# A change to a kernel

A Trainium2 kernel in Tile for eight cores. Each change is traced through the code before it is run; then its result is given, and at the end why.

## The inputs

From the reference program:

~~~python
kernel_name = 'mk_cond_seq_d1_seqx_r4_6c8ee7'
~~~

The reference program's inputs, by name, type and shape, before any split over the cores:

~~~text
x: bfloat16 [32, 256, 288]
cond_1152: bfloat16 [32, 288]
L0_cond_W_qkv: bfloat16 [288, 864]
L0_cond_b_qkv: bfloat16 [864]
L0_cond_W_proj: bfloat16 [288, 288]
L0_cond_b_proj: bfloat16 [288]
L0_cond_W_fc1: bfloat16 [288, 1152]
L0_cond_b_fc1: bfloat16 [1152]
L0_cond_W_fc2: bfloat16 [1152, 288]
L0_cond_b_fc2: bfloat16 [288]
L0_cond_W_ada: bfloat16 [288, 1728]
L0_cond_b_ada: bfloat16 [1728]
~~~

## The kernel

This version passes the check below. Parts that the changes do not touch are left out, as marked.

~~~python
from concourse import mybir
import concourse.bass as bass
from concourse.libnrt import ArmIdentity
from concourse.kernels.custom_comms.operand import get_peer_info
ET = mybir.EngineType
AF = mybir.ActivationFunctionType
ALU = mybir.AluOpType
BF = mybir.dt.bfloat16
F32 = mybir.dt.float32
NB = 4
C = 288
H = 16
D = 18
FF = 1152
NC_ARMS = 128
SHIFT = 40.0
RC_LO, RC_HI = 1e-30, 1e25
PIECES = [(0, 0, 1), (0, 1, 2), (1, 0, 2), (2, 0, 2), (3, 0, 1), (3, 1, 2)]
def input_shard_spec():
    sh = ("core_a", "core_b", "hbm")
    return {"x": (sh, None, None), "cond_1152": (sh, None)}
class Plan:
    LAT = 130
    FILL, COLD = 150, 5100.0
    def __init__(self, fill, busy=None, free=None):
        self.ops, self.fill = [], fill
        self.busy, self.free = dict(busy or {}), list(free or [0.0] * 8)
        self.cold = busy is not None and free is None
    def add(self, eng, dur, fn, deps, rank, take=(), give=()):
        self.ops.append((eng, dur, fn, [d for d in deps if d is not None], rank, take, give))
        return len(self.ops) - 1
    def place(self, take, t):
        free, used, units = self.free, set(), []
        for size in take:
            if size == 2:
                cand = [(max(free[2 * p], free[2 * p + 1]), p, (2 * p, 2 * p + 1)) for p in range(4)
                        if free[2 * p] is not None and free[2 * p + 1] is not None and 2 * p not in used]
            else:
                cand = [(free[k], -k if free[k ^ 1] is None else 8 - k, (k,)) for k in range(8)
                        if free[k] is not None and k not in used]
            if not cand:
                return None
            at, _, banks = min((max(f + self.LAT, t), o, u) for f, o, u in cand)
            t = max(t, at)
            used.update(banks)
            units.append(banks)
        return t, units
    def emit(self):
        ops, n = self.ops, len(self.ops)
# ... lines 50 to 53 left out
                users[d].append(i)
        ready = {i for i in range(n) if not left[i]}
        def start(i):
            eng, _, _, deps, _, take, _ = ops[i]
            t = busy.get(eng, 0.0)
            for d in deps:
                t = max(t, fin[d] + (self.LAT if ops[d][0] != eng else 0 if eng == "PE" else 60))
            return self.place(take, t) if take else (t, [])
        self.fin = fin
        order, done = [], 0
        while done < n:
            best = {}
            for i in ready:
                at = start(i)
                if at is not None:
                    key = (at[0], ops[i][4], i, at[1])
                    if ops[i][0] not in best or key < best[ops[i][0]]:
                        best[ops[i][0]] = key
            t, _, i, got = min(best.values())
            eng, dur, _, _, _, take, give = ops[i]
            if eng == "PE":
                t0 = busy.get(eng, 0.0)
                cold = self.cold and t < self.COLD
                idle = [(f, -k) for k, f in enumerate(free) if f is not None and f + self.LAT <= t0]
                if idle:
                    for _ in range(int((t - t0) / 213 if cold else (t - t0 - 100) / self.FILL)):
                        order.append((t0, len(order), None, -min(idle)[1]))
            done += 1
            fin[i] = busy[eng] = t + dur
            ready.discard(i)
            units[i] = got
# ... lines 85 to 95 left out
        for _, _, i, bank in sorted(order, key=lambda o: o[:2]):
# ... lines 97 to 103 left out
def kernel(tc, ins, outs):
    nc = tc.nc
    x, cond = ins["x"], ins["cond_1152"]
    wqkv_d, bqkv_d = ins["L0_cond_W_qkv"], ins["L0_cond_b_qkv"]
    wproj_d, bproj_d = ins["L0_cond_W_proj"], ins["L0_cond_b_proj"]
    wfc1_d, bfc1_d = ins["L0_cond_W_fc1"], ins["L0_cond_b_fc1"]
# ... lines 110 to 113 left out
    PSUM = bass.MemoryType.PSUM
    with (
        tc.tile_pool(name="const", bufs=1) as cp,
        tc.tile_pool(name="work", bufs=2) as wp,
        tc.tile_pool(name="small", bufs=6) as sp,
        tc.tile_pool(name="dram", bufs=1, space=bass.MemoryType.DRAM) as dp,
        tc.tile_pool(name="psum", bufs=1, space=PSUM) as pp,
    ):
        PS = pp.tile([128, 8, 512], F32, name="PS")
        PB = PS[:].bitcast(BF)
        cin = cp.tile([4, C], BF, name="cin")
        xt = [cp.tile([128, 2, C], BF, name=f"xt{b}") for b in range(NB)]
        wada = cp.tile([97, 3, 6 * C], BF, name="wada")
        wqkv = cp.tile([96, 3, 3 * C], BF, name="wqkv")
        wpad = cp.tile([96, 3, 2, H, 32], BF, name="wpad")
        wproj = cp.tile([97, 3, C], BF, name="wproj")
        wfc1 = cp.tile([128, 3, FF], BF, name="wfc1")
        wfc2 = cp.tile([128, 9, C], BF, name="wfc2")
        brow = cp.tile([1, 2 * C], BF, name="brow")
        browp = cp.tile([1, 2, H, 32], BF, name="browp")
        qkb = cp.tile([128, 4, 2, 1], F32, name="qkb")
        bvb = cp.tile([128, C], BF, name="bvb")
        bf1b = cp.tile([128, 9], BF, name="bf1b")
        bf1 = cp.tile([128, 9], F32, name="bf1")
        bf2 = cp.tile([128, C], BF, name="bf2")
        gb2 = cp.tile([128, NB, C], BF, name="gb2")
        warm = cp.tile([128, 256], BF, name="warm")
        ident = cp.tile([128, 128], BF, name="ident")
        mhalf = cp.tile([128, 2, 1], F32, name="mhalf")
        one = cp.tile([128, 1], F32, name="one")
        oneb = cp.tile([1, 1], BF, name="oneb")
        csT = cp.tile([97, 3, 4], BF, name="csT")
        aone = cp.tile([128, 2, 3, 4], F32, name="aone")
        adaT = cp.tile([128, 4, 3, 4], F32, name="adaT")
        grow = cp.tile([4, 2, C], BF, name="grow")
        gdram = dp.tile([4, 2, C], BF, name="gdram")
        gbc = cp.tile([128, NB, 2, C], BF, name="gbc")
        wpj = cp.tile([97, NB, 3, C], BF, name="wpj")
        hT = [cp.tile([96, 3, 256], BF, name=f"hT{b}") for b in range(NB)]
        h2T = [cp.tile([128, 3, 512], BF, name=f"h2T{p}") for p in range(2)]
        oT = [cp.tile([97, 3, 256], BF, name=f"oT{b}") for b in range(NB)]
        vt = [cp.tile([128, 2, H, D + 1], BF, name=f"vt{b}") for b in range(NB)]
        x2 = [cp.tile([128, 2, C], BF, name=f"x2{b}") for b in range(NB)]
        x2g = [cp.tile([128, 2, C], BF, name=f"x2g{b}") for b in range(NB)]
        mine = [cp.tile([128, 2, C], BF, name=f"mine{b}") for b in range(NB)]
        rcall = cp.tile([128, NB, 2, H, 1], F32, name="rcall")
        every = [cp.tile([128, 7, j1 - j0, C], BF, name=f"every{b}_{j0}") for b, j0, j1 in PIECES]
        q0, q1 = nc.sync, nc.scalar
        def rows(w, p):
            return w.rearrange("(k p) n -> p k n", p=p)
        def load_split(dst, w):
            q0.dma_start(out=dst[:, 0:2, :], in_=rows(w[0:256, :], 128))
            for i in range(4):
                q0.dma_start(out=dst[32 * i:32 * i + 32, 2, :], in_=w[256:288, :])
        q1.dma_start(out=cin[:], in_=cond[:, :])
        q1.dma_start(out=brow[0:1, 0:2 * C], in_=bqkv_d[None, 0:2 * C])
        q0.dma_start(out=xt[0][:], in_=x[0].rearrange("(p j) c -> p j c", j=2))
        q0.dma_start(out=wada[0:96, :, 0:2 * C], in_=rows(wada_d, 96)[:, :, 0:2 * C])
        q0.dma_start(out=wada[96:97, 2, :], in_=bada_d[None, :])
        q0.dma_start(out=wqkv[:], in_=rows(wqkv_d, 96))
        q0.dma_start(out=bvb[:], in_=bqkv_d[2 * C:3 * C].partition_broadcast(128))
        for b in range(1, NB):
            q0.dma_start(out=xt[b][:], in_=x[b].rearrange("(p j) c -> p j c", j=2))
        q0.dma_start(out=wada[0:96, :, 2 * C:6 * C], in_=rows(wada_d, 96)[:, :, 2 * C:6 * C])
        q0.dma_start(out=wproj[0:96, :, :], in_=rows(wproj_d, 96))
        q0.dma_start(out=wproj[96:97, 2, :], in_=bproj_d[None, :])
        q0.dma_start(out=bf2[:], in_=bfc2_d[:].partition_broadcast(128))
        load_split(wfc1, wfc1_d)
        q0.dma_start(out=bf1b[:], in_=bfc1_d.rearrange("(f p) -> p f", p=128))
        q0.dma_start(out=wfc2[:], in_=rows(wfc2_d, 128))
        nc.vector.memset(warm[:], 0.0)
# ... lines 185 to 197 left out
        def kk(k):
            return 97 if k == 2 else 96
# ... lines 200 to 203 left out
        ):
            def fill(bank):
                nc.tensor.matmul(PS[:, bank, 0:256], warm[:, 0:128], warm[:, 0:256], start=True, stop=True)
            def f32(bank, *shape, p=128):
                n = 1
                for k in shape:
                    n *= k
                v = PS[0:p, bank, 0:n]
                if len(shape) == 2:
                    return v.rearrange("p (a b) -> p a b", a=shape[0])
                if len(shape) == 3:
                    return v.rearrange("p (a b c) -> p a b c", a=shape[0], b=shape[1])
                return v
            def b16(bank, a, b, p=128):
                return PB[0:p, bank, 0:a * b].rearrange("p (a b) -> p a b", a=a)
            plan = Plan(fill, {"PE": 700.0})
            def on(eng, dur, fn, deps, rank, take=(), give=()):
                return plan.add(eng, dur, fn, deps, rank, take, give)
            def arrival(t):
                return on(f"dma{t}", t, None, [], 0)
            def ada_pair(slot, v, deps, rank):
                h = {}
                if slot:
                    spans = [(0, 128, 0, 0), (0, 128, 1, 128)] + [(32 * i, 32, 2, 256) for i in range(4)]
                else:
                    spans = [(0, 96, i, 96 * i) for i in range(3)]
                top = 128 if slot else 96
                def mm(banks):
                    h["ps"] = f32(banks[0], 2, 3, 4)
                    for s in range(2):
                        for p0, m, ck, col in spans:
                            for k in range(3):
                                c0 = (v + s) * C + col
                                nc.tensor.matmul(h["ps"][p0:p0 + m, s, ck], wada[0:kk(k), k, c0:c0 + m],
                                                 csT[0:kk(k), k, :], start=k == 0, stop=k == 2)
                a = on("PE", 1000 if slot else 500, mm, deps, rank, [1])
                return on("DVE", 110, lambda: nc.vector.tensor_tensor(
                    adaT[0:top, slot:slot + 2], h["ps"][0:top], aone[0:top], op=ALU.add), [a], rank, give=[(a, 0)])
            def cond_chain(rank):
                h = {}
                def tr(banks):
                    h["ps"] = b16(banks[0], 3, 4, p=96)
                    for k in range(3):
                        nc.tensor.transpose(h["ps"][:, k, :], cin[:, k * 96:(k + 1) * 96], ident[0:4, 0:4])
                def th():
                    h["th"] = sp.tile([96, 3, 4], F32, name="th")
                    nc.scalar.activation(h["th"][:], h["ps"], AF.Tanh, scale=0.5)
                def half():
                    h["half"] = sp.tile([96, 3, 4], F32, name="half")
                    nc.vector.tensor_scalar(h["half"][:], h["ps"], 0.5, None, op0=ALU.mult)
                a = on("PE", 80, tr, [arrival(3600)], rank, [1])
                b = on("ACT", 100, th, [a], rank)
                c = on("DVE", 80, half, [a], rank)
                return on("DVE", 80, lambda: nc.vector.scalar_tensor_tensor(
                    csT[0:96, :, :], h["th"][:], 1.0, h["half"][:], op0=ALU.add, op1=ALU.mult),
                    [b, c], rank, give=[(a, 0)])
            def gates(deps, rank):
                ends = []
                for gi, v in ((0, 2), (1, 5)):
                    h = {}
                    def mm(banks, h=h, v=v):
                        h["ps"] = f32(banks[0], C, p=4)
                        for k in range(3):
                            nc.tensor.matmul(h["ps"], csT[0:kk(k), k, :], wada[0:kk(k), k, v * C:(v + 1) * C],
                                             start=k == 0, stop=k == 2)
                    a = on("PE", 450, mm, deps, rank, [1])
                    ends.append(on("DVE", 365, lambda h=h, gi=gi: nc.vector.tensor_copy(grow[:, gi, :], h["ps"]),
                                   [a], rank, give=[(a, 0)]))
# ... lines 272 to 275 left out
                return on("SP", 5500, bounce, ends, rank)
            def fold(b, deps, rank):
                def f(k):
                    nc.gpsimd.tensor_tensor(wpj[0:kk(k), b, k, :], wproj[0:kk(k), k, :],
                                            gbc[0:kk(k), b, 0, :], op=ALU.mult)
                ops = [on("Pool", 690, lambda k=k: f(k), deps, rank) for k in range(3)]
                on("DVE", 220, lambda: nc.vector.tensor_tensor(gb2[:, b], bf2[:], gbc[:, b, 1, :], op=ALU.mult),
                   deps, b + 3.2)
                return ops
            def stats(h, src, j):
                if j == 0:
                    h["mv"] = sp.tile([128, 2, 2], F32, name="mv")
                    h["st"] = sp.tile([128, 2, 6], F32, name="st")
                nc.vector.bn_stats(h["st"][:, j], src[:, j, :])
                if j == 1:
                    for i in range(2):
                        nc.vector.bn_aggr(h["mv"][:, i], h["st"][:, i])
            def rstd(h):
                h["rs"] = sp.tile([128, 2, 1], F32, name="rs")
                nc.gpsimd.tensor_scalar(h["rs"][:], h["mv"][:, :, 1:2], 1e-6, None, op0=ALU.add)
                nc.gpsimd.tensor_tensor(h["rs"][:], h["rs"][:], mhalf[:], op=ALU.pow)
            def normalize(h, src, on_dve, wide):
                xn = h["xn"] = wp.tile([128, 2, 384], BF, name="xn", bufs=6)
                if not on_dve:
                    nm = sp.tile([128, 2, 1], F32, name="nm")
                    nc.gpsimd.tensor_tensor(nm[:], h["mv"][:, :, 0:1], h["rs"][:], op=ALU.mult)
                    nc.gpsimd.tensor_scalar(nm[:], nm[:], -1.0, None, op0=ALU.mult)
                for j in range(2):
                    if wide:
                        parts = [(xn[:, j, 0:256], src[:, j, 0:256]),
                                 (xn[:, j, 256:384].rearrange("p (r c) -> p r c", r=4),
                                  src[:, j, None, 256:288].to_broadcast([128, 4, 32]))]
                    else:
                        parts = [(xn[:, j, 0:C], src[:, j])]
                    for o, i in parts:
                        if on_dve:
                            nc.vector.tensor_scalar(o, i, h["mv"][:, j, 0:1], h["rs"][:, j],
                                                    op0=ALU.subtract, op1=ALU.mult)
                        else:
                            nc.gpsimd.tensor_scalar(o, i, h["rs"][:, j], nm[:, j], op0=ALU.mult, op1=ALU.add)
            def turn(h, s_sh, bank):
                w = h["w"] = 128 if s_sh else 96
                tp = h["tp"] = b16(bank, 3, 256, p=w)
                for j in range(2):
                    for k in range(3):
                        nc.tensor.transpose(tp[:, k, j * 128:(j + 1) * 128], h["xn"][:, j, k * w:(k + 1) * w], ident[:])
            def modulate(h, dst, k, b, s_sh, eng):
                sh, sc = adaT[0:h["w"], s_sh, k, b:b + 1], adaT[0:h["w"], s_sh + 1, k, b:b + 1]
                if eng == "ACT":
                    nc.scalar.activation(dst[:, k], h["tp"][:, k], AF.Identity, bias=sh, scale=sc)
                else:
                    nc.vector.tensor_scalar(dst[:, k], h["tp"][:, k], sc, sh, op0=ALU.mult, op1=ALU.add)
            def norm_ops(src, deps, rank, on_dve, wide):
                h = {}
                a = on("DVE", 370, lambda: stats(h, src, 0), deps[:1] if wide else deps, rank)
                a = on("DVE", 530, lambda: stats(h, src, 1), [a] + deps, rank)
                a = on("Pool", 850, lambda: rstd(h), [a], rank)
                if on_dve:
                    a = on("DVE", 930 if wide else 560, lambda: normalize(h, src, True, wide), [a], rank)
                else:
                    a = on("Pool", 2000 if wide else 1600, lambda: normalize(h, src, False, wide), [a], rank)
                return h, a
            def turn_ops(h, dst, b, s_sh, deps, ada, rank, engs):
                a = on("PE", 400, lambda banks: turn(h, s_sh, banks[0]), deps, rank, [1])
                return [on(e, 320 if e == "DVE" else 450, lambda k=k, e=e: modulate(h, dst, k, b, s_sh, e),
                           [a, ada], rank, give=[(a, 0)] if k == 2 else ())
                        for k, e in enumerate(engs)]
            def h2view(b):
                return h2T[b // 2][:, :, (b % 2) * 256:(b % 2) * 256 + 256]
            def windows(src):
                return bass.AP(src.tensor, src.offset, [list(src.ap[0]), [C, 2], [D, 8], [1, D]])
            def pad_ops(k, half, eng, deps, rank):
                def f():
                    e = nc.vector if eng == "DVE" else nc.gpsimd
                    c0 = half * 8 * D
                    e.tensor_copy(wpad[:, k, :, 8 * half:8 * half + 8, 0:D], windows(wqkv[:, k, c0:c0 + 32]))
                return on(eng, 210 if eng == "DVE" else 620, f, deps, rank)
            def bias_ops(deps, rank):
                h = {}
                def mm(banks):
                    h["ps"] = f32(banks[0], 4, 2, 1)
                    for g in range(4):
                        for s in range(2):
                            nc.tensor.matmul(h["ps"][:, g, s], browp[0:1, s, 4 * g:4 * g + 4].rearrange(
                                "p h d -> p (h d)"), oneb[:], start=True, stop=True)
                def pad():
                    src = brow[0:1, 0:32]
                    nc.gpsimd.tensor_copy(
                        browp[:, :, :, 0:D],
                        bass.AP(src.tensor, src.offset, [list(src.ap[0]), [C, 2], [D, H], [1, D]]))
                a = on("Pool", 1100, pad, deps, rank)
                a = on("PE", 250, mm, [a], rank, [1])
                return on("DVE", 75, lambda: nc.vector.tensor_copy(qkb[:], h["ps"]), [a], rank, give=[(a, 0)])
            def qk_mm(h, b, g, bank):
                h["ps"] = ps = f32(bank, 2, 256)
                for s in range(2):
                    for k in range(3):
                        nc.tensor.matmul(ps[:, s, :], wpad[:, k, s, 4 * g:4 * g + 4].rearrange("p h d -> p (h d)"),
                                         hT[b][:, k, :], start=k == 0, stop=k == 2)
            def qk_out_act(h, qk, g):
                for s in range(2):
                    nc.scalar.activation(qk[:, g, s], h["ps"][:, s], AF.Identity, bias=qkb[:, g, s])
            def qk_out(h, qk, g):
                nc.vector.tensor_tensor(qk[:, g], h["ps"], qkb[:, g].to_broadcast([128, 2, 256]), op=ALU.add)
            def v_mm(h, b, j, bank):
                h["ps"] = ps = f32(bank, C)
                for k in range(3):
                    nc.tensor.matmul(ps, hT[b][:, k, j * 128:(j + 1) * 128], wqkv[:, k, 2 * C:3 * C],
                                     start=k == 0, stop=k == 2)
            def v_out(h, b, j):
                nc.vector.tensor_tensor(
                    vt[b][:, j, :, 0:D], h["ps"].rearrange("p (h d) -> p h d", h=H),
                    bvb[:].rearrange("p (h d) -> p h d", h=H), op=ALU.add)
            def score_mm(h, qk, g, banks):
                for i in range(2):
                    h[g, i] = PS[:, banks[i]:banks[i] + 2, :].rearrange("p m (t q) -> p m t q", t=2)
                for kt in range(2):
                    for m in range(4):
                        r = 32 * m
                        nc.tensor.matmul(h[g, m // 2][:, m % 2, kt, :], qk[r:r + 32, g, 1, kt * 128:(kt + 1) * 128],
                                         qk[r:r + 32, g, 0, :], start=True, stop=True)
            def score_exp(h, pt, g, i):
                h0 = 4 * g + 2 * i
                nc.scalar.activation(pt[:, h0:h0 + 2], h[g, i], AF.Exp, bias=-SHIFT, scale=D ** -0.5)
            def pv_mm(h, b, j, pt, bank):
                ops = h[j] = f32(bank, H, D + 1)
                for hd in range(H):
# ... lines 403 to 405 left out
            def pv_out(h, b, j, osb):
                nc.vector.tensor_tensor(
                    osb[:, j, :].rearrange("p (h d) -> p h d", h=H), h[j][:, :, 0:D],
                    rcall[:, b, j].to_broadcast([128, H, D]), op=ALU.mult)
            def o_turn(h, osb, bank):
                tp = h["tp"] = b16(bank, 3, 256, p=96)
                for j in range(2):
                    for k in range(3):
                        nc.tensor.transpose(tp[:, k, j * 128:(j + 1) * 128], osb[:, j, k * 96:(k + 1) * 96], ident[:])
            def proj_mm(h, b, j, bank):
                ps = h["pj", j] = f32(bank, C)
                for k in range(3):
# ... lines 418 to 423 left out
            turns = [0]
            def next_bank():
                turns[0] = (turns[0] + 1) % 8
                return turns[0]
            def exact_batch(b):
                h = {}
                qk = wp.tile([128, 4, 2, 256], BF, name="qk")
                for g in range(4):
                    qk_mm(h, b, g, next_bank())
                    qk_out(h, qk, g)
                pt = wp.tile([128, H, 2, 256], BF, name="pt")
                for hd in range(H):
                    r, g = 32 * (hd % 4), hd // 4
                    for j in range(2):
                        ps = f32(next_bank(), 256)
                        nc.tensor.matmul(ps, qk[r:r + 32, g, 0, j * 128:(j + 1) * 128], qk[r:r + 32, g, 1, :],
                                         start=True, stop=True)
                        mx = sp.tile([128, 1], F32, name="mx")
                        nc.vector.tensor_reduce(mx[:], ps, axis=mybir.AxisListType.X, op=ALU.max)
                        nc.vector.tensor_scalar(mx[:], mx[:], -(D ** -0.5), None, op0=ALU.mult)
                        pr = wp.tile([128, 256], BF, name="pr")
                        nc.scalar.activation(pr[:], ps, AF.Exp, bias=mx[:], scale=D ** -0.5)
                        tp = b16(next_bank(), 2, 128)
                        for kt in range(2):
                            nc.tensor.transpose(tp[:, kt, :], pr[:, kt * 128:(kt + 1) * 128], ident[:])
                        nc.vector.tensor_copy(pt[:, hd, :, j * 128:(j + 1) * 128], tp)
                osb = wp.tile([128, 2, C], BF, name="osb", bufs=4)
                for j in range(2):
                    pv_mm(h, b, j, pt, next_bank())
                    nc.vector.reciprocal(rcall[:, b, j], h[j][:, :, D:D + 1])
                    pv_out(h, b, j, osb)
                o_turn(h, osb, next_bank())
                nc.vector.tensor_copy(oT[b][0:96, :, :], h["tp"])
                for j in range(2):
                    proj_mm(h, b, j, next_bank())
                    proj_out(h, b, j)
                    x2g_add(b, j)
                n = {}
                stats(n, x2[b], 0)
                stats(n, x2[b], 1)
                rstd(n)
                normalize(n, x2[b], True, True)
                return n
            gls = [wp.tile([128, 9, 512], BF, name="gl") for _ in range(2)]
            def fc1_mm(h, b0, nb, f0, banks):
                toks = h2T[b0 // 2][:, :, (b0 % 2) * 256:(b0 % 2 + nb) * 256]
                for i in range(3):
                    h[f0 + i] = f32(banks[i], 256 * nb)
                for i in range(3):
                    f = f0 + i
                    for k in range(2):
                        nc.tensor.matmul(h[f], wfc1[:, k, f * 128:(f + 1) * 128], toks[:, k, :],
                                         start=k == 0, stop=False)
                for i in range(3):
                    f = f0 + i
                    r = 32 * i
                    nc.tensor.matmul(h[f], wfc1[r:r + 32, 2, f * 128:(f + 1) * 128], toks[r:r + 32, 2, :],
                                     start=False, stop=True)
            def gelu(h, b0, nb, f):
                nc.scalar.activation(gls[b0 // 2][:, f, (b0 % 2) * 256:(b0 % 2 + nb) * 256], h[f],
                                     AF.Gelu_apprx_tanh, bias=bf1[:, f:f + 1])
            def fc1_ops(b0, nb, deps, rank, first=None):
                h, ends = {}, []
                for f0 in (0, 3, 6):
                    a = on("PE", 2080 if nb == 2 else 1150, lambda banks, f0=f0: fc1_mm(h, b0, nb, f0, banks), deps,
                           rank + f0 * .01, [1, 1, 1])
                    for i in range(3):
                        f = f0 + i
                        ends.append(on("ACT", (572 if nb == 2 else 360) + (1300 if first and f == 0 else 0),
                                       lambda f=f: gelu(h, b0, nb, f), [a] + (first or []), rank + f * .001,
                                       give=[(a, i)]))
                return ends
            def fc2_mm(h, b, j, fs, bank):
                t0 = (b % 2) * 256 + j * 128
                if bank is not None:
# ... lines 499 to 501 left out
            def fc2_out(h, b, j):
                tmp = wp.tile([128, C], BF, name="tmp")
# ... lines 504 to 533 left out
            qks = [wp.tile([128, 4, 2, 256], BF, name="qk") for _ in range(0)]
# ... lines 535 to 539 left out
            pads = [[pad_ops(k, half, "DVE" if half == 0 else "Pool", [wq], -75 + half) for k in range(3)]
                    for half in range(2)]
# ... lines 542 to 544 left out
            gate1 = [None]
            def prepare(b, after):
                if b:
                    norm[b] = norm_ops(xt[b], [arr[b], after], b - 2.2, False, False)
                else:
                    norm[0] = norm_ops(xt[0], [arr[0]], -85, True, False)
                h, a = norm[b]
                turned[b] = turn_ops(h, hT[b], b, 0, [a], ada1, b - 1.4 if b else -78,
                                     ("DVE", "ACT", "DVE") if b == 0 else ("DVE",) * 3)
            prepare(0, None)
            more = {}
            late_by = 1.6
            def attend(b):
                h = {}
                ends = []
                qkh = {}
                def qk_first(h_, g, bank):
                    if "qk" not in qkh:
                        qkh["qk"] = wp.tile([128, 4, 2, 256], BF, name="qk")
                    qk_mm(h_, b, g, bank)
                for g in range(4):
                    hh = {}
                    a = on("PE", 790, lambda banks, hh=hh, g=g: qk_first(hh, g, banks[0]), turned[b] + pads[g // 2],
                           b - 0.95 + 0.25 * g, [1])
                    act = g == 3 or (b == 0 and g == 1)
                    ends.append(on("ACT" if act else "DVE", 720 if act else 605, lambda hh=hh, g=g, act=act: (
                        qk_out_act if act else qk_out)(hh, qkh["qk"], g), [a, biased], b - 0.94 + 0.25 * g,
                        give=[(a, 0)]))
                    if b == 0 and g == 1:
                        gate1[0] = ends[0]
                vds = []
                for j in range(2):
                    hv = {}
                    a = on("PE", 450, lambda banks, hv=hv, j=j: v_mm(hv, b, j, banks[0]), turned[b] + [wq], b + 0.1, [1])
                    vds.append(on("DVE", 370, lambda hv=hv, j=j: v_out(hv, b, j), [a, ones_v[b]], b + 0.11,
                                  give=[(a, 0)]))
                exs, scores = [], []
                def ex_first(g, i):
                    if "pt" not in h:
                        h["pt"] = wp.tile([128, H, 2, 256], BF, name="pt")
                    score_exp(h, h["pt"], g, i)
                for g in range(4):
                    a = on("PE", 480, lambda banks, g=g: score_mm(h, qkh["qk"], g, banks), [ends[g]], b + g * .25 - 100, [2, 2])
                    scores.append(a)
                    for i in range(2):
                        exs.append(on("ACT", 904, lambda g=g, i=i: ex_first(g, i), [a], b + g * .25 + i * .01,
                                      give=[(a, i)]))
                oms = []
                def om_first(j):
                    if "osb" not in h:
                        h["osb"] = wp.tile([128, 2, C], BF, name="osb", bufs=4)
                    pv_out(h, b, j, h["osb"])
# ... lines 597 to 602 left out
                a = on("DVE", 465, lambda: nc.vector.tensor_copy(oT[b][0:96, :, :], h["tp"]), [a, ones_o[b]],
                       b + late_by + .01, give=[(a, 0)])
# ... lines 605 to 612 left out
            bf1c = on("DVE", 70, lambda: nc.vector.tensor_copy(bf1[:], bf1b[:]), [arrival(14000)], 0.9)
            more["fold"] = [fold(b, [gbar], b + 0.5) for b in range(NB)]
            xns2, h2d, allom = [], {}, []
            for b in range(NB):
# ... lines 617 to 619 left out
                    prepare(2, turned[1][0])
                    prepare(3, turned[2][0])
                allom += oms
                h, a = norm_ops(x2[b], ds, b + late_by + .2, b == NB - 1, True)
                xns2.append(h)
                last_norm = a
                if b < 3:
                    h2d[b] = turn_ops(h, h2view(b), b, 2, [a], ada2, b + late_by + .4, ("DVE",) * 3)
            fl = {}
            def flag_vec():
                lim = sp.tile([128, NB * 2 * H], F32, name="lim")
                fl["cnt"] = sp.tile([128, 1], F32, name="cnt")
                rcf = rcall[:].rearrange("p b j h o -> p (b j h o)")
                nc.vector.tensor_scalar(lim[:], rcf, RC_LO, RC_HI, op0=ALU.max, op1=ALU.min)
                nc.vector.scalar_tensor_tensor(lim[:], lim[:], 1.0, rcf, op0=ALU.mult, op1=ALU.not_equal,
                                               accum_out=fl["cnt"][:])
            def flag_sum(banks):
                fl["ps"] = f32(banks[0], 1, p=1)
                nc.tensor.matmul(fl["ps"], fl["cnt"][:], one[:], start=True, stop=True)
            def flag_out():
                fl["flag"] = sp.tile([1, 1], mybir.dt.int32, name="flag")
                nc.vector.tensor_copy(fl["flag"][:], fl["ps"])
# ... lines 642 to 656 left out
                turned3 = turn_ops(norms[3], h2view(3), 3, 2, [earlier(last_norm)], None, -10, ("DVE", "ACT", "DVE"))
# ... lines 658 to 684 left out
~~~

## The check

Each version is built for the chip and then run in the instruction-level simulator with its race detector on. The run must end, and the outputs must be finite and agree with the reference within bounds. A version can fail by a data race, a semaphore race, a deadlock, NaN or inf, wrong values, a read of memory that it has not written, or a refusal by the build. The simulator fills memory that was never written with NaN and refuses most reads of bytes that still belong to an earlier tile. Tile gives a tile its slot at its first write; tiles of one tag take their slots in the order in which the code first writes them, while other ready work may be reordered; a deadlock over slots is found when the kernel is built. The race detector takes semaphore waits and drains, with what follows from them, as order. Queue order serves between TensorE's matmuls and transposes, except in the row-tile case below; on another engine it does not order a compute instruction's write after an earlier compute instruction's read, whatever the distance. It also counts as data races, when nothing orders them, two engines on one PSUM bank and 32-partition quadrant, reads included; two matmuls from different row tiles of one tiling mode into one bank and quadrant; and two Pool instructions in which different Q7 cores both read or both write the same 16 partitions, the cores being counted from each operand's start partition. A wait on an engine's compute instruction covers its earlier compute instructions. Most reads of SBUF or PSUM bytes last written under another tensor's name are refused, padding included.

## Change 1, to the kernel above

~~~diff
--- before.py
+++ after.py
@@ -20,14 +20,14 @@
     sh = ("core_a", "core_b", "hbm")
     return {"x": (sh, None, None), "cond_1152": (sh, None)}
 class Plan:
-    LAT = 130
+    LAT, TURN, STAY = 130, 109, 0.15
     FILL, COLD = 150, 5100.0
     def __init__(self, fill, busy=None, free=None):
         self.ops, self.fill = [], fill
         self.busy, self.free = dict(busy or {}), list(free or [0.0] * 8)
         self.cold = busy is not None and free is None
-    def add(self, eng, dur, fn, deps, rank, take=(), give=()):
-        self.ops.append((eng, dur, fn, [d for d in deps if d is not None], rank, take, give))
+    def add(self, eng, dur, fn, deps, rank, take=(), give=(), mode="ww"):
+        self.ops.append((eng, dur, fn, [d for d in deps if d is not None], rank, take, give, mode))
         return len(self.ops) - 1
     def place(self, take, t):
         free, used, units = self.free, set(), []
@@ -54,23 +54,24 @@
                 users[d].append(i)
         ready = {i for i in range(n) if not left[i]}
         def start(i):
-            eng, _, _, deps, _, take, _ = ops[i]
+            eng, _, _, deps, _, take = ops[i][:6]
             t = busy.get(eng, 0.0)
             for d in deps:
                 t = max(t, fin[d] + (self.LAT if ops[d][0] != eng else 0 if eng == "PE" else 60))
             return self.place(take, t) if take else (t, [])
         self.fin = fin
-        order, done = [], 0
+        order, done, now = [], 0, "w"
         while done < n:
             best = {}
             for i in ready:
                 at = start(i)
                 if at is not None:
-                    key = (at[0], ops[i][4], i, at[1])
+                    turns = ops[i][0] == "PE" and ops[i][7][0] != now
+                    key = (at[0], ops[i][4] + turns * self.STAY, i, at[1])
                     if ops[i][0] not in best or key < best[ops[i][0]]:
                         best[ops[i][0]] = key
             t, _, i, got = min(best.values())
-            eng, dur, _, _, _, take, give = ops[i]
+            eng, dur, _, _, _, take, give, mode = ops[i]
             if eng == "PE":
                 t0 = busy.get(eng, 0.0)
                 cold = self.cold and t < self.COLD
@@ -78,6 +79,8 @@
                 if idle:
                     for _ in range(int((t - t0) / 213 if cold else (t - t0 - 100) / self.FILL)):
                         order.append((t0, len(order), None, -min(idle)[1]))
+                dur += (mode[0] != now) * self.TURN
+                now = mode[1]
             done += 1
             fin[i] = busy[eng] = t + dur
             ready.discard(i)
@@ -124,8 +127,8 @@
         cin = cp.tile([4, C], BF, name="cin")
         xt = [cp.tile([128, 2, C], BF, name=f"xt{b}") for b in range(NB)]
         wada = cp.tile([97, 3, 6 * C], BF, name="wada")
-        wqkv = cp.tile([96, 3, 3 * C], BF, name="wqkv")
-        wpad = cp.tile([96, 3, 2, H, 32], BF, name="wpad")
+        wqkv = cp.tile([128, 3, 3 * C], BF, name="wqkv")
+        wpad = cp.tile([128, 3, 2, H, 32], BF, name="wpad")
         wproj = cp.tile([97, 3, C], BF, name="wproj")
         wfc1 = cp.tile([128, 3, FF], BF, name="wfc1")
         wfc2 = cp.tile([128, 9, C], BF, name="wfc2")
@@ -149,7 +152,7 @@
         gdram = dp.tile([4, 2, C], BF, name="gdram")
         gbc = cp.tile([128, NB, 2, C], BF, name="gbc")
         wpj = cp.tile([97, NB, 3, C], BF, name="wpj")
-        hT = [cp.tile([96, 3, 256], BF, name=f"hT{b}") for b in range(NB)]
+        hT = [cp.tile([128, 3, 256], BF, name=f"hT{b}") for b in range(NB)]
         h2T = [cp.tile([128, 3, 512], BF, name=f"h2T{p}") for p in range(2)]
         oT = [cp.tile([97, 3, 256], BF, name=f"oT{b}") for b in range(NB)]
         vt = [cp.tile([128, 2, H, D + 1], BF, name=f"vt{b}") for b in range(NB)]
@@ -161,16 +164,16 @@
         q0, q1 = nc.sync, nc.scalar
         def rows(w, p):
             return w.rearrange("(k p) n -> p k n", p=p)
-        def load_split(dst, w):
+        def load_split(dst, w, copies):
             q0.dma_start(out=dst[:, 0:2, :], in_=rows(w[0:256, :], 128))
-            for i in range(4):
+            for i in range(copies):
                 q0.dma_start(out=dst[32 * i:32 * i + 32, 2, :], in_=w[256:288, :])
         q1.dma_start(out=cin[:], in_=cond[:, :])
         q1.dma_start(out=brow[0:1, 0:2 * C], in_=bqkv_d[None, 0:2 * C])
         q0.dma_start(out=xt[0][:], in_=x[0].rearrange("(p j) c -> p j c", j=2))
         q0.dma_start(out=wada[0:96, :, 0:2 * C], in_=rows(wada_d, 96)[:, :, 0:2 * C])
         q0.dma_start(out=wada[96:97, 2, :], in_=bada_d[None, :])
-        q0.dma_start(out=wqkv[:], in_=rows(wqkv_d, 96))
+        load_split(wqkv, wqkv_d, 2)
         q0.dma_start(out=bvb[:], in_=bqkv_d[2 * C:3 * C].partition_broadcast(128))
         for b in range(1, NB):
             q0.dma_start(out=xt[b][:], in_=x[b].rearrange("(p j) c -> p j c", j=2))
@@ -178,7 +181,7 @@
         q0.dma_start(out=wproj[0:96, :, :], in_=rows(wproj_d, 96))
         q0.dma_start(out=wproj[96:97, 2, :], in_=bproj_d[None, :])
         q0.dma_start(out=bf2[:], in_=bfc2_d[:].partition_broadcast(128))
-        load_split(wfc1, wfc1_d)
+        load_split(wfc1, wfc1_d, 4)
         q0.dma_start(out=bf1b[:], in_=bfc1_d.rearrange("(f p) -> p f", p=128))
         q0.dma_start(out=wfc2[:], in_=rows(wfc2_d, 128))
         nc.vector.memset(warm[:], 0.0)
@@ -217,17 +220,13 @@
             def b16(bank, a, b, p=128):
                 return PB[0:p, bank, 0:a * b].rearrange("p (a b) -> p a b", a=a)
             plan = Plan(fill, {"PE": 700.0})
-            def on(eng, dur, fn, deps, rank, take=(), give=()):
-                return plan.add(eng, dur, fn, deps, rank, take, give)
+            def on(eng, dur, fn, deps, rank, take=(), give=(), mode="ww"):
+                return plan.add(eng, dur, fn, deps, rank, take, give, mode)
             def arrival(t):
                 return on(f"dma{t}", t, None, [], 0)
             def ada_pair(slot, v, deps, rank):
                 h = {}
-                if slot:
-                    spans = [(0, 128, 0, 0), (0, 128, 1, 128)] + [(32 * i, 32, 2, 256) for i in range(4)]
-                else:
-                    spans = [(0, 96, i, 96 * i) for i in range(3)]
-                top = 128 if slot else 96
+                spans = [(0, 128, 0, 0), (0, 128, 1, 128)] + [(32 * i, 32, 2, 256) for i in range(4 if slot else 2)]
                 def mm(banks):
                     h["ps"] = f32(banks[0], 2, 3, 4)
                     for s in range(2):
@@ -236,9 +235,9 @@
                                 c0 = (v + s) * C + col
                                 nc.tensor.matmul(h["ps"][p0:p0 + m, s, ck], wada[0:kk(k), k, c0:c0 + m],
                                                  csT[0:kk(k), k, :], start=k == 0, stop=k == 2)
-                a = on("PE", 1000 if slot else 500, mm, deps, rank, [1])
+                a = on("PE", 1000 if slot else 660, mm, deps, rank, [1])
                 return on("DVE", 110, lambda: nc.vector.tensor_tensor(
-                    adaT[0:top, slot:slot + 2], h["ps"][0:top], aone[0:top], op=ALU.add), [a], rank, give=[(a, 0)])
+                    adaT[:, slot:slot + 2], h["ps"], aone[:], op=ALU.add), [a], rank, give=[(a, 0)])
             def cond_chain(rank):
                 h = {}
                 def tr(banks):
@@ -294,19 +293,17 @@
                 h["rs"] = sp.tile([128, 2, 1], F32, name="rs")
                 nc.gpsimd.tensor_scalar(h["rs"][:], h["mv"][:, :, 1:2], 1e-6, None, op0=ALU.add)
                 nc.gpsimd.tensor_tensor(h["rs"][:], h["rs"][:], mhalf[:], op=ALU.pow)
-            def normalize(h, src, on_dve, wide):
+            def normalize(h, src, on_dve, copies):
+                h["copies"] = copies
                 xn = h["xn"] = wp.tile([128, 2, 384], BF, name="xn", bufs=6)
                 if not on_dve:
                     nm = sp.tile([128, 2, 1], F32, name="nm")
                     nc.gpsimd.tensor_tensor(nm[:], h["mv"][:, :, 0:1], h["rs"][:], op=ALU.mult)
                     nc.gpsimd.tensor_scalar(nm[:], nm[:], -1.0, None, op0=ALU.mult)
                 for j in range(2):
-                    if wide:
-                        parts = [(xn[:, j, 0:256], src[:, j, 0:256]),
-                                 (xn[:, j, 256:384].rearrange("p (r c) -> p r c", r=4),
-                                  src[:, j, None, 256:288].to_broadcast([128, 4, 32]))]
-                    else:
-                        parts = [(xn[:, j, 0:C], src[:, j])]
+                    parts = [(xn[:, j, 0:256], src[:, j, 0:256]),
+                             (xn[:, j, 256:256 + 32 * copies].rearrange("p (r c) -> p r c", r=copies),
+                              src[:, j, None, 256:288].to_broadcast([128, copies, 32]))]
                     for o, i in parts:
                         if on_dve:
                             nc.vector.tensor_scalar(o, i, h["mv"][:, j, 0:1], h["rs"][:, j],
@@ -314,26 +311,28 @@
                         else:
                             nc.gpsimd.tensor_scalar(o, i, h["rs"][:, j], nm[:, j], op0=ALU.mult, op1=ALU.add)
             def turn(h, s_sh, bank):
-                w = h["w"] = 128 if s_sh else 96
-                tp = h["tp"] = b16(bank, 3, 256, p=w)
+                h["tp"] = b16(bank, 3, 256)
                 for j in range(2):
                     for k in range(3):
-                        nc.tensor.transpose(tp[:, k, j * 128:(j + 1) * 128], h["xn"][:, j, k * w:(k + 1) * w], ident[:])
+                        w = 32 * h["copies"] if k == 2 else 128
+                        nc.tensor.transpose(h["tp"][0:w, k, j * 128:(j + 1) * 128],
+                                            h["xn"][:, j, k * 128:k * 128 + w], ident[:])
             def modulate(h, dst, k, b, s_sh, eng):
-                sh, sc = adaT[0:h["w"], s_sh, k, b:b + 1], adaT[0:h["w"], s_sh + 1, k, b:b + 1]
+                w = 32 * h["copies"] if k == 2 else 128
+                sh, sc = adaT[0:w, s_sh, k, b:b + 1], adaT[0:w, s_sh + 1, k, b:b + 1]
                 if eng == "ACT":
-                    nc.scalar.activation(dst[:, k], h["tp"][:, k], AF.Identity, bias=sh, scale=sc)
+                    nc.scalar.activation(dst[0:w, k], h["tp"][0:w, k], AF.Identity, bias=sh, scale=sc)
                 else:
-                    nc.vector.tensor_scalar(dst[:, k], h["tp"][:, k], sc, sh, op0=ALU.mult, op1=ALU.add)
-            def norm_ops(src, deps, rank, on_dve, wide):
+                    nc.vector.tensor_scalar(dst[0:w, k], h["tp"][0:w, k], sc, sh, op0=ALU.mult, op1=ALU.add)
+            def norm_ops(src, deps, rank, on_dve, copies):
                 h = {}
-                a = on("DVE", 370, lambda: stats(h, src, 0), deps[:1] if wide else deps, rank)
+                a = on("DVE", 370, lambda: stats(h, src, 0), deps[:1] if copies == 4 else deps, rank)
                 a = on("DVE", 530, lambda: stats(h, src, 1), [a] + deps, rank)
                 a = on("Pool", 850, lambda: rstd(h), [a], rank)
                 if on_dve:
-                    a = on("DVE", 930 if wide else 560, lambda: normalize(h, src, True, wide), [a], rank)
+                    a = on("DVE", 930, lambda: normalize(h, src, True, copies), [a], rank)
                 else:
-                    a = on("Pool", 2000 if wide else 1600, lambda: normalize(h, src, False, wide), [a], rank)
+                    a = on("Pool", 2000, lambda: normalize(h, src, False, copies), [a], rank)
                 return h, a
             def turn_ops(h, dst, b, s_sh, deps, ada, rank, engs):
                 a = on("PE", 400, lambda banks: turn(h, s_sh, banks[0]), deps, rank, [1])
@@ -347,8 +346,8 @@
             def pad_ops(k, half, eng, deps, rank):
                 def f():
                     e = nc.vector if eng == "DVE" else nc.gpsimd
-                    c0 = half * 8 * D
-                    e.tensor_copy(wpad[:, k, :, 8 * half:8 * half + 8, 0:D], windows(wqkv[:, k, c0:c0 + 32]))
+                    c0, p = half * 8 * D, 64 if k == 2 else 128
+                    e.tensor_copy(wpad[0:p, k, :, 8 * half:8 * half + 8, 0:D], windows(wqkv[0:p, k, c0:c0 + 32]))
                 return on(eng, 210 if eng == "DVE" else 620, f, deps, rank)
             def bias_ops(deps, rank):
                 h = {}
@@ -366,25 +365,40 @@
                 a = on("Pool", 1100, pad, deps, rank)
                 a = on("PE", 250, mm, [a], rank, [1])
                 return on("DVE", 75, lambda: nc.vector.tensor_copy(qkb[:], h["ps"]), [a], rank, give=[(a, 0)])
-            def qk_mm(h, b, g, bank):
-                h["ps"] = ps = f32(bank, 2, 256)
+            def qk_mm(h, b, g0, bank):
                 for s in range(2):
-                    for k in range(3):
-                        nc.tensor.matmul(ps[:, s, :], wpad[:, k, s, 4 * g:4 * g + 4].rearrange("p h d -> p (h d)"),
-                                         hT[b][:, k, :], start=k == 0, stop=k == 2)
+                    for i in range(2):
+                        ps, g = h[g0 + i, s] = PS[:, bank + s, 256 * i:256 * i + 256], g0 + i
+                        for k in range(2):
+                            nc.tensor.matmul(ps, wpad[:, k, s, 4 * g:4 * g + 4].rearrange("p h d -> p (h d)"),
+                                             hT[b][:, k, :], start=k + i == 0, stop=False)
+                for i in range(2):
+                    h[g0 + i] = PS[:, bank:bank + 2, 256 * i:256 * i + 256]
+            def qk_rest(h, b, g0):
+                for g in (g0, g0 + 1):
+                    for s in range(2):
+                        r = 32 * s
+                        nc.tensor.matmul(h[g, s][0], wpad[r:r + 32, 2, s, 4 * g:4 * g + 4].rearrange("p h d -> p (h d)"),
+                                         hT[b][r:r + 32, 2, :], start=False, stop=g > g0)
             def qk_out_act(h, qk, g):
                 for s in range(2):
-                    nc.scalar.activation(qk[:, g, s], h["ps"][:, s], AF.Identity, bias=qkb[:, g, s])
+                    nc.scalar.activation(qk[:, g, s], h[g][:, s], AF.Identity, bias=qkb[:, g, s])
             def qk_out(h, qk, g):
-                nc.vector.tensor_tensor(qk[:, g], h["ps"], qkb[:, g].to_broadcast([128, 2, 256]), op=ALU.add)
-            def v_mm(h, b, j, bank):
-                h["ps"] = ps = f32(bank, C)
-                for k in range(3):
-                    nc.tensor.matmul(ps, hT[b][:, k, j * 128:(j + 1) * 128], wqkv[:, k, 2 * C:3 * C],
-                                     start=k == 0, stop=k == 2)
+                nc.vector.tensor_tensor(qk[:, g], h[g], qkb[:, g].to_broadcast([128, 2, 256]), op=ALU.add)
+            def v_mm(h, b, banks):
+                for j in range(2):
+                    h["v", j] = f32(banks[j], C)
+                    for k in range(2):
+                        nc.tensor.matmul(h["v", j], hT[b][:, k, j * 128:(j + 1) * 128], wqkv[:, k, 2 * C:3 * C],
+                                         start=k == 0, stop=False)
+            def v_rest(h, b):
+                for j in range(2):
+                    r = 32 * j
+                    nc.tensor.matmul(h["v", j], hT[b][r:r + 32, 2, j * 128:(j + 1) * 128],
+                                     wqkv[r:r + 32, 2, 2 * C:3 * C], start=False, stop=True)
             def v_out(h, b, j):
                 nc.vector.tensor_tensor(
-                    vt[b][:, j, :, 0:D], h["ps"].rearrange("p (h d) -> p h d", h=H),
+                    vt[b][:, j, :, 0:D], h["v", j].rearrange("p (h d) -> p h d", h=H),
                     bvb[:].rearrange("p (h d) -> p h d", h=H), op=ALU.add)
             def score_mm(h, qk, g, banks):
                 for i in range(2):
@@ -425,12 +439,18 @@
             def next_bank():
                 turns[0] = (turns[0] + 1) % 8
                 return turns[0]
+            def next_pair():
+                turns[0] = (turns[0] | 1) + 2
+                return (turns[0] - 1) % 8
             def exact_batch(b):
                 h = {}
                 qk = wp.tile([128, 4, 2, 256], BF, name="qk")
-                for g in range(4):
-                    qk_mm(h, b, g, next_bank())
-                    qk_out(h, qk, g)
+                for g0 in (0, 2):
+                    bank = next_pair()
+                    qk_mm(h, b, g0, bank)
+                    qk_rest(h, b, g0)
+                    for g in (g0, g0 + 1):
+                        qk_out(h, qk, g)
                 pt = wp.tile([128, H, 2, 256], BF, name="pt")
                 for hd in range(H):
                     r, g = 32 * (hd % 4), hd // 4
@@ -462,7 +482,7 @@
                 stats(n, x2[b], 0)
                 stats(n, x2[b], 1)
                 rstd(n)
-                normalize(n, x2[b], True, True)
+                normalize(n, x2[b], True, 4)
                 return n
             gls = [wp.tile([128, 9, 512], BF, name="gl") for _ in range(2)]
             def fc1_mm(h, b0, nb, f0, banks):
@@ -485,8 +505,8 @@
             def fc1_ops(b0, nb, deps, rank, first=None):
                 h, ends = {}, []
                 for f0 in (0, 3, 6):
-                    a = on("PE", 2080 if nb == 2 else 1150, lambda banks, f0=f0: fc1_mm(h, b0, nb, f0, banks), deps,
-                           rank + f0 * .01, [1, 1, 1])
+                    a = on("PE", 1940 if nb == 2 else 1030, lambda banks, f0=f0: fc1_mm(h, b0, nb, f0, banks), deps,
+                           rank + f0 * .01, [1, 1, 1], mode="wt")
                     for i in range(3):
                         f = f0 + i
                         ends.append(on("ACT", (572 if nb == 2 else 360) + (1300 if first and f == 0 else 0),
@@ -545,50 +565,52 @@
             gate1 = [None]
             def prepare(b, after):
                 if b:
-                    norm[b] = norm_ops(xt[b], [arr[b], after], b - 2.2, False, False)
+                    norm[b] = norm_ops(xt[b], [arr[b], after], b - 2.2, False, 2)
                 else:
-                    norm[0] = norm_ops(xt[0], [arr[0]], -85, True, False)
+                    norm[0] = norm_ops(xt[0], [arr[0]], -85, True, 2)
                 h, a = norm[b]
                 turned[b] = turn_ops(h, hT[b], b, 0, [a], ada1, b - 1.4 if b else -78,
                                      ("DVE", "ACT", "DVE") if b == 0 else ("DVE",) * 3)
             prepare(0, None)
-            more = {}
+            more, scored = {}, {}
             late_by = 1.6
             def attend(b):
                 h = {}
                 ends = []
                 qkh = {}
-                def qk_first(h_, g, bank):
+                def qk_first(h_, g, act):
                     if "qk" not in qkh:
                         qkh["qk"] = wp.tile([128, 4, 2, 256], BF, name="qk")
-                    qk_mm(h_, b, g, bank)
+                    (qk_out_act if act else qk_out)(h_, qkh["qk"], g)
                 for g in range(4):
-                    hh = {}
-                    a = on("PE", 790, lambda banks, hh=hh, g=g: qk_first(hh, g, banks[0]), turned[b] + pads[g // 2],
-                           b - 0.95 + 0.25 * g, [1])
+                    if g % 2 == 0:
+                        hh = {}
+                        a = on("PE", 1050, lambda banks, hh=hh, g=g: qk_mm(hh, b, g, banks[0]),
+                               turned[b] + pads[g // 2], b - 0.95 + 0.25 * g, [2])
+                        c = on("PE", 262, lambda hh=hh, g=g: qk_rest(hh, b, g), [a], b - 0.94 + 0.25 * g, mode="tt")
                     act = g == 3 or (b == 0 and g == 1)
-                    ends.append(on("ACT" if act else "DVE", 720 if act else 605, lambda hh=hh, g=g, act=act: (
-                        qk_out_act if act else qk_out)(hh, qkh["qk"], g), [a, biased], b - 0.94 + 0.25 * g,
-                        give=[(a, 0)]))
+                    ends.append(on("ACT" if act else "DVE", 720 if act else 605, lambda hh=hh, g=g, act=act: qk_first(hh, g, act),
+                        [c, biased] + ends[g - 1:g] * (g % 2) + scored.get(b - 2, []), b - 0.94 + 0.25 * g, give=[(a, 0)] if g % 2 else ()))
                     if b == 0 and g == 1:
                         gate1[0] = ends[0]
                 vds = []
-                for j in range(2):
-                    hv = {}
-                    a = on("PE", 450, lambda banks, hv=hv, j=j: v_mm(hv, b, j, banks[0]), turned[b] + [wq], b + 0.1, [1])
-                    vds.append(on("DVE", 370, lambda hv=hv, j=j: v_out(hv, b, j), [a, ones_v[b]], b + 0.11,
-                                  give=[(a, 0)]))
+                a = on("PE", 600, lambda banks: v_mm(h, b, banks), turned[b] + [wq], b + 0.1, [1, 1])
+                c = on("PE", 148, lambda: v_rest(h, b), [a], b + 0.1, mode="tt")
+                for j in range(2):
+                    vds.append(on("DVE", 370, lambda j=j: v_out(h, b, j), [c, ones_v[b]], b + 0.11, give=[(a, j)]))
                 exs, scores = [], []
                 def ex_first(g, i):
                     if "pt" not in h:
                         h["pt"] = wp.tile([128, H, 2, 256], BF, name="pt")
                     score_exp(h, h["pt"], g, i)
                 for g in range(4):
-                    a = on("PE", 480, lambda banks, g=g: score_mm(h, qkh["qk"], g, banks), [ends[g]], b + g * .25 - 100, [2, 2])
+                    a = on("PE", 262, lambda banks, g=g: score_mm(h, qkh["qk"], g, banks), [ends[g]],
+                           b + g * .25 - 100, [2, 2], mode="tt")
                     scores.append(a)
                     for i in range(2):
                         exs.append(on("ACT", 904, lambda g=g, i=i: ex_first(g, i), [a], b + g * .25 + i * .01,
                                       give=[(a, i)]))
+                scored[b] = scores
                 oms = []
                 def om_first(j):
                     if "osb" not in h:
@@ -620,7 +642,7 @@
                     prepare(2, turned[1][0])
                     prepare(3, turned[2][0])
                 allom += oms
-                h, a = norm_ops(x2[b], ds, b + late_by + .2, b == NB - 1, True)
+                h, a = norm_ops(x2[b], ds, b + late_by + .2, b == NB - 1, 4)
                 xns2.append(h)
                 last_norm = a
                 if b < 3:
~~~

### Trace

1. Hunks in order.
 - `Plan`: `TURN`, `STAY`, an eighth tuple field `mode`, `now`, and PE key and duration changes.
 - `wqkv`, `wpad`, `hT`: 96 to 128 partitions.
 - `load_split`: gains `copies`; `wqkv` is loaded with 2, `wfc1` with 4.
 - `on`: passes `mode`.
 - `ada_pair`: 128-partition spans for slot 0 with two 32-row copies; DVE add over all partitions.
 - `normalize`, `turn`, `modulate`, `norm_ops`: `wide` becomes `copies`; `w` is 64 or 128 for k=2.
 - `pad_ops`: `p` is 64 for k=2.
 - `qk_mm`/`qk_rest`, `v_mm`/`v_rest`: K split into 128+128+32; two groups per PSUM bank pair.
 - `next_pair` and `exact_batch`.
 - `fc1_ops` durations and mode.
 - `attend`: pair take `[2]`, v take `[1, 1]`, `scored` deps.

2. Planner. `ops[i][:6]` and the eight-name unpack agree with `add`. `fn` dispatch and the lines building `left` are left out (emit), so whether they index or unpack cannot be seen. `now` starts at "w", and every mode string has two characters. Added `TURN` changes the planner's times, and through them its order. Order shifts alone do not alter what Tile synchronises.

3. Loads. `rows(w[0:256, :], 128)` gives [128, 2, 864] into `dst[:, 0:2, :]`. Two copies of `w[256:288, :]` go to partitions 0-31 and 32-63 of chunk 2. Chunk 2 of `wqkv` above partition 63 is unwritten. Its readers are `wqkv[0:p, k, ...]` with p=64, `wqkv[r:r + 32, 2, ...]` with r 0 and 32, and `wqkv[:, k, ...]` with k in 0, 1. None reaches it. Per-partition bytes do not grow.

4. `wpad`. Columns 0:18 come from `pad_ops`; k=0,1 on 128 partitions, k=2 on 64. The zeroing of columns 18:32 lies in omitted lines that the diff does not alter, so its partition span cannot be read. `qk_rest` reads rows 0-31 (s=0) and 32-63 (s=1), inside the 64 copied.

5. Normalised input. With copies=2, `xn` columns 256:320 hold two copies of features 256:288. `turn` k=2 transposes `xn[:, j, 256:320]` into `tp[0:64]`, and `modulate` touches `0:64` in `tp`, `adaT` and `dst`. With copies=4 the widths are 128, as `fc1_mm` needs for rows 0, 32 and 64. `exact_batch` passes 4, and `normalize` sets `h["copies"]` before any turn of that dict. Indices close.

6. Slot 0 of `ada_pair`. Spans are chunks 0 and 1 on 128 partitions, then chunk 2 on partitions 0-31 and 32-63. The add reads `h["ps"]` on all 128 partitions. Does it read PSUM that this op never wrote? Yes: partitions 64-127, columns 8-11 and 20-23. The result lands in `adaT[64:128, 0:2, 2]`, which `modulate` never uses for slot 0, as w=64. What remains is whether those bytes were ever written. `PS` is one tile, so no other tile's ownership arises.

7. Bank history for that read. `PE` starts at 700 and the condition transposes wait for arrival 3600 plus LAT 130, so t is at least 3730. If nothing else on PE comes first, idle fills number int(3030/213)=14. Their bank is `-min(idle)[1]` with all free 0.0, which is 7, and `fill` writes columns 0:256 on all 128 partitions with zeros. `place` for one bank among eight free gives `8 - k`, smallest at 7, so the transposes take 7. It is given back by the op that makes `csT`; ada depends on `csT`, so free+LAT is no later than its start and 7 is again the choice unless held. If 7 is held, `-k` prefers 6. Fills while 7 is busy go to 6, the highest bank with free 0.0. After the transposes end at about 3810, two cross-engine hops and DVE work leave over 400 for the next ada, enough for at least one fill. Stale bytes in 7 or 6 are thus finite. A third bank would need both held at that moment; the ada deps are in omitted lines, so this is not fully closed.

8. `qk_mm` flags. Bank `bank + s`: i=0, k=0 has start; its `first_mm` clears the bits of the whole 2 KiB bank on all four quadrants, since M=128. i=1, k=0 has start False; columns 256-511 have clear bits and are overwritten. Later k and `qk_rest` accumulate. No second start falls in the bank, which is the idiom that the Trainium skill's PSUM page allows for two groups on disjoint columns. The last write in each bank carries stop. Values are complete: 128+128+32=288 rows.

9. Row tiles. `qk_rest` sends row tile 0 to `bank` and tile 32 to `bank+1` for both g. `v_rest` sends tile 0 to `banks[0]` and tile 32 to `banks[1]`. Do two row tiles of one mode meet in a bank? No. The full-height matmuls into the same bank come earlier in another mode, and the TensorE page states that matmuls start and complete in program order. Reuse of a bank passes through a DVE or ACT read that waits for TensorE.

10. Evacuation. `h[g]` is `PS[:, bank:bank+2, 256i:256i+256]`, [128, 2, 256], matching `qkb[:, g].to_broadcast`. With b=0, g=0 goes to DVE and g=1 to ACT on the same banks. Would they collide? The planner dep `ends[g - 1:g]` fixes their emission order, and Tile serialises two engines on one bank within a tensor; `PS` is one tensor. The pair is given only at odd g, after the even op. Variables `a`, `c`, `hh` keep the even trip's values on the odd trip.

11. Slots. Tag `qk` has 2 buffers; the first write is now in the evacuation. For b=2, `scored[0]` is in the deps, so the last readers of batch 0's tile are emitted before batch 2's first write. b=3 likewise waits on `scored[1]`. Could held pairs starve a score of its two pairs? Batch 2 holds at most two of four pairs, leaving two for score 0. Batch 3 would also need to be turned before scores 0 end, and its Pool chain follows turn 2. That looks unlikely, though omitted start times prevent a total.

12. `exact_batch`: turns 0 gives 3, bank 2; then 5, bank 4; from 7 it gives 9, bank 0, and `next_bank` then gives 2. Pairs are even and never cross bank 7. Dict keys 0 and 1 are overwritten by `pv_mm` only after `qk_out`.

13. Weighing: accumulation, row tiles and slots close on printed lines, and so do partition widths except for the zeroing of `wpad` columns 18:32. The riskiest new access is the 128-partition add in `ada_pair`, held by the fills that write banks 7 and 6 and by `adaT[0:w]` discarding the extra rows. Second is pair starvation in the planner. The forecast is a pass.

Verdict before the run: it passes the check (chance of passing: 73 in 100).

### Result

The version passed the check.

## Why change 1 passed

A near version deadlocked:

~~~text
concourse.bass_interp.DeadlockException: Deadlock detected!
Tile qk_732 (needed by I-769, InstTensorTensor from kernel.py::387) is waiting for a slot of tag 'qk' (without tag= or offset=, a tile's tag is its name) of pool 'work' (bufs=2); all of that tag's slots are held by qk_485, qk_663.
If the tiles on a line above must be live at the same time, raise bufs= for their tag or give some of them another tag.
Core 0, ins I-774, InstTensorTensor from kernel.py::400 deadlocked waiting for instruction I-769, InstTensorTensor from kernel.py::387 to start in instruction I-774
[cut]
~~~

From that version to this one (the hunks that bear on the fault; 3 others are left out):

~~~diff
--- before.py
+++ after.py
@@ -573,5 +573,5 @@
                                      ("DVE", "ACT", "DVE") if b == 0 else ("DVE",) * 3)
             prepare(0, None)
-            more = {}
+            more, scored = {}, {}
             late_by = 1.6
             def attend(b):
@@ -579,18 +579,17 @@
                 ends = []
                 qkh = {}
-                def qk_first(h_, g, bank):
+                def qk_first(h_, g, act):
                     if "qk" not in qkh:
                         qkh["qk"] = wp.tile([128, 4, 2, 256], BF, name="qk")
-                    qk_mm(h_, b, g, bank)
+                    (qk_out_act if act else qk_out)(h_, qkh["qk"], g)
                 for g in range(4):
                     if g % 2 == 0:
                         hh = {}
-                        a = on("PE", 1050, lambda banks, hh=hh, g=g: qk_first(hh, g, banks[0]),
+                        a = on("PE", 1050, lambda banks, hh=hh, g=g: qk_mm(hh, b, g, banks[0]),
                                turned[b] + pads[g // 2], b - 0.95 + 0.25 * g, [2])
                         c = on("PE", 262, lambda hh=hh, g=g: qk_rest(hh, b, g), [a], b - 0.94 + 0.25 * g, mode="tt")
                     act = g == 3 or (b == 0 and g == 1)
-                    ends.append(on("ACT" if act else "DVE", 720 if act else 605, lambda hh=hh, g=g, act=act: (
-                        qk_out_act if act else qk_out)(hh, qkh["qk"], g), [c, biased] + ends[g - 1:g] * (g % 2),
-                        b - 0.94 + 0.25 * g, give=[(a, 0)] if g % 2 else ()))
+                    ends.append(on("ACT" if act else "DVE", 720 if act else 605, lambda hh=hh, g=g, act=act: qk_first(hh, g, act),
+                        [c, biased] + ends[g - 1:g] * (g % 2) + scored.get(b - 2, []), b - 0.94 + 0.25 * g, give=[(a, 0)] if g % 2 else ()))
                     if b == 0 and g == 1:
                         gate1[0] = ends[0]
@@ -612,4 +611,5 @@
                         exs.append(on("ACT", 904, lambda g=g, i=i: ex_first(g, i), [a], b + g * .25 + i * .01,
                                       give=[(a, i)]))
+                scored[b] = scores
                 oms = []
                 def om_first(j):
~~~

The most fragile place is tag `qk`, with two buffers for four batches. Change 1 moves the `tile` call into the evacuation op; Tile's slot rule dates the slot from the first write in any case. The planner may emit batch 2's evacuation on DVE before batch 0's scores. That write would then wait for a slot whose remaining readers depend on work queued behind it.

The line that prevents this is the dependency `scored.get(b - 2, [])`, filled by `scored[b] = scores`. Every evacuation of batch b follows all four `score_mm` ops of batch b-2 in the plan. These are the last readers of that `qk` tile in the printed code, so the release no longer depends on later DVE work.

The near version has only `[c, biased] + ends[g - 1:g] * (g % 2)`. Its message matches: `qk_732`, needed by I-769 at a tensor_tensor, waits while `qk_485` and `qk_663` hold both slots, and I-774 waits for I-769 to start. Likely these are batches 2, 0 and 1, with I-769 in `qk_out`; the message does not name the batches.

The passing kernel before the change has no `scored`. In the printed lines, nothing but its planned order kept it safe there. The near version's deadlock is found at build, so no program reaches a chip.

The trace in hindsight. Step 11 decided it: it names the two `qk` buffers and the `scored` dependency, the lines tied to the near version's message. One count is false. Step 7 says "two cross-engine hops"; by the planner's model the path to the next ada has three (PE to ACT, ACT to DVE, DVE to PE): 3810+130+100+130+80+130 = 4380, a gap of 570, which still exceeds 400. The pass settles, for this simulated build, step 7's third-bank doubt and step 11's starvation doubt. Step 11's "the first write is now in the evacuation" is wrong in its "now": before the change `qk_out` and `qk_out_act` already made the first write, and only the `tile` call moved. Step 2's "Order shifts alone do not alter what Tile synchronises" is too broad: the planned order decides where a slot wait falls, and with it whether tag `qk` can deadlock. Steps 2, 4 and 7 rested partly on left-out lines, and step 11's "looks unlikely" was a guess.

To carry over. When a planner reorders evacuations that first write a tile of a two-buffer tag, check that each such write depends on the last readers of the tile two batches earlier, or that those readers depend on no work queued behind it. Where the `tile` call stands does not matter, because the slot is taken at the first write.
